# A change to a kernel

A Trainium2 kernel in raw Bass. Each change is traced through the code before it is run; then its result is given, and at the end why.

## The inputs

From the reference program:

~~~python
kernel_name = 'mk_seq_postln_d1_jaxref_r4_95c1f3'
~~~

The reference program's inputs, by name, type and shape:

~~~text
L0_attn_x: float32 [8, 1024, 256]
L0_attn_w_q: float32 [256, 256]
L0_attn_s_q: float32 []
L0_attn_b_q: float32 [256]
L0_attn_w_k: float32 [256, 256]
L0_attn_s_k: float32 []
L0_attn_b_k: float32 [256]
L0_attn_w_v: float32 [256, 256]
L0_attn_s_v: float32 []
L0_attn_b_v: float32 [256]
L0_attn_w_o: float32 [256, 256]
L0_attn_s_o: float32 []
L0_attn_b_o: float32 [256]
L0_ffn_w_gate: float32 [704, 256]
L0_ffn_w_up: float32 [704, 256]
L0_ffn_w_down: float32 [256, 704]
~~~

## The kernel

This version passes the check below. Parts that the changes do not touch are left out, as marked.

~~~python
import itertools
import math
from contextlib import ExitStack
from dataclasses import dataclass
from typing import Callable
import concourse.bass as bass
from concourse import mybir
F32 = mybir.dt.float32
F32R = mybir.dt.float32r
BF16 = mybir.dt.bfloat16
ALU = mybir.AluOpType
ACT = mybir.ActivationFunctionType
AX = mybir.AxisListType
P = 128
BANK = 512
NB, S, H = 8, 1024, 256
T = NB * S
NH, D = 16, 16
I = 704
BLK = 16
HC = H // P
GH = 4
NG = NH // GH
AV = 32
GP = GH // 2
HALF = P // 2
PARTS_Q = (0, 0, 1)
PARTS_K = (0, 1, 0)
SLOTS = len(PARTS_Q)
DV = D + 1
NTILES = T // P
KR = SLOTS * D
KM = KR + 2
SCORE_ORDER = (1, 3, 0, 2)
ALONE_ORDER = (1, 0, 3, 2)
# ... lines 36 to 41 stand in the diff
SB = 16
MU = GH * (S // P)
AHEAD = 6
LEAD = 2 * AHEAD
BQ = 32
ARRIVED = 16 * 2 * (P // BQ)
# ... lines 48 to 64 left out
class At:
    def __init__(self, r, k, unroll):
        self.r, self.k, self.u = r, k, unroll
    def plus(self, d):
        return At(self.r, self.k + d, self.u)
    def lin(self, a, c=0):
        return a * self.k + c if self.r is None else self.r * (a * self.u) + (a * self.k + c)
    def slot(self, n):
        return self.k % n
    def turn(self, n, a, c=0):
        if self.r is None:
            return a * (self.k // n) + c
        return self.r * (a * (self.u // n)) + (a * (self.k // n) + c)
    def ok(self, n):
        return self.r is not None or 0 <= self.k < n
# ... lines 80 to 88 left out
def wait(eng, sem, n):
    if isinstance(n, int):
        if n > 0:
            eng.wait_ge(sem, n)
    else:
        assert n.min_val > 0
        eng.wait_ge(sem, n)
class Chain:
    def __init__(self, eng, sem, per_step, i):
        self.eng, self.sem, self.n, self.per, self.i = eng, sem, 0, per_step, i
# ... lines 99 to 106 left out
def max_column(u):
    half, pair, t = max_tile_at(u)
    return (half * GP + pair) * (S // P) + t
class MaximaOut:
    def __init__(self, turned_rows, mrow, turned, parted, arrived):
        self.turned_rows, self.mrow, self.turned, self.parted, self.arrived = turned_rows, mrow, turned, parted, arrived
    def turn(self, nc, dve, negmax, i):
        wait(dve, self.parted, i.lin(2))
        nc.vector.transpose(self.turned_rows[:, :], negmax[:, i.slot(RING)]).then_inc(self.turned, 1)
    def part(self, nc, pool, i):
        pool.wait_ge(self.turned, i.lin(1, 1))
        wait(pool, self.arrived, i.lin(ARRIVED))
# ... lines 119 to 122 left out
    def into_stack(self, sp, qs, i):
        sp.wait_ge(self.parted, i.lin(2, 2))
        for part in range(2):
            rows = qs[KR + part:P:HALF, i.slot(RING)].bitcast(F32).rearrange("a j (t b q) -> a (j t) b q", b=P // BQ,
                                                                             q=BQ)
            for b in range(P // BQ):
                sp.dma_start(rows[:, :, b, :], self.mrow[b * BQ:(b + 1) * BQ, part].bitcast(F32)
                             ).then_inc(self.arrived, 16)
def build(nc, x, w_q, s_q, b_q, w_k, s_k, b_k, w_v, s_v, b_v, w_o, s_o, b_o, w_gate, w_up, w_down, out):
    x_tok = x.rearrange("b s h -> (b s) h")
    out_tok = out.rearrange("b s h -> (b s) h")
# ... lines 134 to 139 stand in the diff
        local = lambda inner: lambda name, shape, dt=F32: inner.enter_context(nc.sbuf_tensor(name, shape, dt))
        ps = ctx.enter_context(nc.psum_tensor("ps", [P, 8, BANK], F32))
        ident = sb("ident", [P, P])
        wT = sb("wT", [P, 2, HC, H])
        s_all = sb("s_all", [P, 4])
        b_col = sb("b_col", [P, 2, HC])
        b_row = sb("b_row", [P, 2, H])
        amax_w = sb("amax_w", [P, 3, 8 * H // BLK])
        rcp_w = sb("rcp_w", [P, 3, 8 * H // BLK])
        numbers = sb("numbers", [P, 4])
        qs = sb("qs", [P, RING, GP, S], F32R)
        ks = sb("ks", [P, RING, GP, S], F32R)
# ... lines 152 to 155 left out
        craw = sb("craw", [P, QH, BANK])
        sums = sb("sums", [GH * SB, QH, BANK // SB])
        maxima_out = MaximaOut(turned_rows, mrow, sem("mrow_turned"), sem("mrow_parted"), sem("mrow_in"))
        qk_stored = [sem(f"qk_stored{j}") for j in range(2)]
        craw_ready = sem("craw_ready")
# ... lines 161 to 168 stand in the diff
        ffn_w_in = [sem(f"ffn_w_in{j}") for j in range(3)]
        qk_float = sem("qk_float")
        v_ready = sem("v_ready")
        wt_psum = sem("wt_psum")
        wt_ready = sem("wt_ready")
        wt_split = sem("wt_split")
        scales_done = sem("scales_done")
        with ExitStack() as inner:
            sbi = local(inner)
            vals = sbi("vals", [P, NTILES, NH, DV])
            first = project(nc, sbi, sem, x_tok, (w_q, w_k, w_v, w_o), (s_q, s_k, s_v, s_o), (b_q, b_k, b_v, b_o),
# ... lines 180 to 187 stand in the diff
        room = sb("room", [P, PR * GH * BANK])
        fq = sb("fq", [P, 3 * 4 * H])
        wd = sb("wd", [P, HC, I])
# ... lines 191 to 202 stand in the diff
            def _(sp):
                first.sync(sp)
                second.sync(sp)
                third.sync(sp, range(TILES_RUN))
# ... lines 207 to 226 left out
def project(nc, sb, sem, x_tok, ws, ss, bs, ffn_ws, amax_w, rcp_w, scales_done, qk_dram, vals, ps, ident, wT, s_all, b_col, b_row, numbers, weights_in,
            qk_consts_in, vo_consts_in, qs, ks, stack_in, negmax, maxima_out, qk_stored, qk_float, v_ready):
    C = BANK
    NCH = T // C
    TJ = C // P
# ... lines 232 to 235 left out
    MX, QK, VV = 2, 4, 6
# ... lines 237 to 240 left out
    xin = sb("xin", [P, 2, TJ, H])
# ... lines 242 to 255 left out
    x_in = [sem(f"x_in{j}") for j in range(2)]
# ... lines 257 to 274 left out
    def unit_at(u):
        group, n = divmod(u, MU)
# ... lines 277 to 284 left out
        return (At(None, k, 2) for k in range(NCH))
    def load_chunk(eng, i):
        eng.dma_start(xin[:, i.slot(2)], x_tok[bass.ds(i.lin(C), C), :].rearrange("(j p) h -> p j h", p=P)
                      ).then_inc(x_in[i.slot(2)], 16)
    def sync(sp):
# ... lines 290 to 306 left out
        def stage_weights(job):
            if job is None:
                return
            wait(sp, scales_done, 3 * job)
            src = (ffn_ws[2].rearrange("(c p) i -> p c i", p=P) if job == 2
                   else ffn_ws[job].rearrange("(j p) h -> p j h", p=I // 8))
            dst = staged(job).rearrange("p (c i) -> p c i", c=src.shape[1])
            sp.dma_start(dst, src).then_inc(stage_in, 16)
        for i in chunks():
# ... lines 316 to 319 left out
            for m in range(4):
                sp.wait_ge(qk_split, i.lin(4, m + 1))
                half = qk_dram[m // 2].rearrange("t b (c p) n -> b c p t n", p=P)
                half = half[bass.ds(i.turn(2, 1), 1), m % 2, :, :, i.slot(2) * C:(i.slot(2) + 1) * C]
                sp.dma_start(half.rearrange("b p t n -> (b p) t n"),
                             parts[:, i.slot(2), m].bitcast(F32)).then_inc(qk_stored[i.slot(2)], 16)
    def gpsimd(pool):
# ... lines 327 to 334 left out
        for m in range(2, 4):
            pool.dma_start(s_all[:, m:m + 1], ss[m].partition_broadcast(P)).then_inc(vo_consts_in, 16)
            pool.dma_start(b_row[:, m - 2], bs[m].partition_broadcast(P)).then_inc(vo_consts_in, 16)
        pool.wait_ge(ident_ready, 1)
        nc.gpsimd.memset(vals[:, 0:LAST, :, D:DV], 1.0).then_inc(v_ones, 1)
        for n, value in enumerate((EPS, -0.5, 1e-12, FLAT)):
            nc.gpsimd.memset(numbers[:, n:n + 1], value).then_inc(numbers_ready, 1)
        pool.wait_ge(v_ones, 1)
        pool.wait_ge(numbers_ready, 4)
        for half in range(2):
# ... lines 345 to 348 left out
        nc.gpsimd.memset(vals[:, LAST:, :, D:DV], 1.0).then_inc(v_ones, 1)
        maxima_out.part(nc, pool, At(None, 0, RING))
    def tensor(pe):
        def weights_by_input(m):
# ... lines 353 to 355 left out
            for c in range(HC):
                for o in range(HC):
                    last = nc.tensor.transpose(ps[:, w_bank(m), c * H + o * P:c * H + (o + 1) * P],
                                               w_nat[:, m, o, c * P:(c + 1) * P], ident[:, :])
            last.then_inc(wT_psum, 1)
        def transpose_x(i):
            pe.wait_ge(x_in[i.slot(2)], i.turn(2, 16, 16))
            wait(pe, xT_ready, i.lin(1))
            for c in range(HC):
                for j in range(TJ):
                    last = nc.tensor.transpose(ps[:, c, j * P:(j + 1) * P],
                                               xin[:, i.slot(2), j, c * P:(c + 1) * P], ident[:, :])
            last.then_inc(xT_psum, 1)
        def max_unit(i, k):
# ... lines 370 to 372 left out
            group, t, pair, bank = unit_at(u)
            if u % MU == 0:
                pe.wait_ge(stack_in[group], LOADS)
            wait(pe, max_read, u)
            for half in range(2):
                rows = slice(half * HALF, half * HALF + KR)
                last = nc.tensor.matmul(ps[:, MX + half, :], qs[rows, group, pair, t * P:(t + 1) * P],
                                        ks[rows, group, pair, bank * BANK:(bank + 1) * BANK],
                                        start=True, stop=True)
            last.then_inc(max_psum, 1)
        def queries_and_keys(i, m):
            wait(pe, qk_float, i.lin(4, m - 1))
            for n, (a, b) in enumerate(PROJECTED):
# ... lines 386 to 388 left out
                for c in range(HC):
                    last = nc.tensor.matmul(ps[:, QK + m % 2, :], wqk[:, a, m // 2, c, (m % 2) * P:(m % 2 + 1) * P],
                                            x_half[:, i.slot(2), c, :], start=n == 0 and c == 0,
                                            stop=n == len(PROJECTED) - 1 and c == HC - 1)
            last.then_inc(qk_psum, 1)
        def values(i, j):
            if j % 2 == 0:
                wait(pe, v_ready, i.lin(2, j // 2 - 1))
            for c in range(HC):
                last = nc.tensor.matmul(ps[:, VV + j // 2, (j % 2) * H:(j % 2 + 1) * H],
                                        xT[:, i.slot(2), c, j * P:(j + 1) * P], wT[:, 0, c, :],
                                        start=c == 0, stop=c == HC - 1)
            if j % 2 == 1:
                last.then_inc(v_psum, 1)
# ... lines 403 to 439 left out
    def scalar(act):
        def copy_xT(i):
# ... lines 442 to 444 left out
            wait(act, v_psum, i.lin(2, -2))
            nc.scalar.activation(xh[:, i.slot(2)], ps[:, 0:2, :], ACT.Copy).then_inc(xh_ready, 1)
            nc.scalar.activation(xT[:, i.slot(2)], ps[:, 0:2, :], ACT.Copy).then_inc(xT_ready, 1)
        def copy_weights(m):
            act.wait_ge(wT_psum, m + 1)
            dst = wqk[:, 0, m] if m < 2 else wT[:, m - 2]
            nc.scalar.activation(dst, ps[:, w_bank(m), :].rearrange("p (c o) -> p c o", c=HC),
                                 ACT.Copy).then_inc(wT_ready, 1)
        def copy_qk(i, m):
            act.wait_ge(qk_psum, i.lin(4, m + 1))
            wait(act, qk_split, i.lin(4, m - 1))
# ... lines 456 to 465 left out
        for i in chunks():
# ... lines 467 to 470 left out
            wait(act, qk_stored[i.slot(2)], i.turn(2, 64))
# ... lines 472 to 480 left out
    def vector(dve):
        def take_max(i, k):
            u = units(i)[k]
            if u is not None:
                group, t, pair, bank = unit_at(u)
# ... lines 486 to 489 left out
        def whole_max(group, tiles, done):
            whole, first, second = (a.rearrange("p (h t) -> p h t", t=S // P)[:, :, 0:tiles]
                                    for a in (negmax[:, group], halfmax[:, group, 0], halfmax[:, group, 1]))
            dve.wait_ge(max_read, done)
# ... lines 494 to 507 left out
        def weight_scales(job):
# ... lines 509 to 516 left out
            nc.vector.tensor_scalar(amax_w[0:np_, job, 0:nb], amax_w[0:np_, job, 0:nb], 1.0 / 6.0, 1e-12,
                                    ALU.mult, ALU.max).then_inc(scales_done, 1)
            dve.wait_ge(scales_done, 3 * job + 2)
            nc.vector.reciprocal(rcp_w[0:np_, job, 0:nb], amax_w[0:np_, job, 0:nb]).then_inc(scales_done, 1)
        def values(i, n):
            dve.wait_ge(v_psum, i.lin(2, n + 1))
            for j in (2 * n, 2 * n + 1):
                last = nc.vector.scalar_tensor_tensor(
# ... lines 525 to 528 left out
            last.then_inc(v_ready, 1)
# ... lines 530 to 559 left out
def ffn_weight_jobs(wgu, wd):
    np_ = wgu.shape[0]
    return [(wgu[:, 0].rearrange("p j (n e) -> p (j n) e", e=BLK), np_, 8 * H // BLK),
            (wgu[:, 1].rearrange("p j (n e) -> p (j n) e", e=BLK), np_, 8 * H // BLK),
            (wd[:, :, :].rearrange("p c (n e) -> p (c n) e", e=BLK), P, HC * I // BLK)]
def invert_sums(nc, dve, i, sums, craw_stored, rden_ready):
    for qh in range(QH):
        dve.wait_ge(craw_stored[qh], i.lin(32, 32))
    nc.vector.reciprocal(sums[:, :, :], sums[:, :, :]).then_inc(rden_ready, 1)
def store_rden(sp, i, rden_dram, sums, rden_ready, rden_stored):
    sp.wait_ge(rden_ready, i.lin(1, 1))
    n = i.lin(1)
# ... lines 572 to 589 stand in the diff
    part = (PARTS_Q, PARTS_K)[side][j]
    for half in range(2):
        src = groups[part, bass.ds(i.lin(1), 1), half].rearrange("x d j n -> (x d) j n")
        at = half * HALF + j * D
        eng.dma_start(stack[at:at + D, n].bitcast(F32), src).then_inc(stack_in[n], 16)
def load_stacks(eng, i, qk_dram, qs, ks, stack_in):
    for side, stack in enumerate((qs, ks)):
        for j in range(len(PARTS_Q)):
# ... lines 598 to 604 stand in the diff
    SRING = 3
    MX, SC, PV = 0, 4, 7
    WB = I // 8
    FQ_PER_GROUP = 8
    FQ_STEPS = 6 * (2 * len(MIDS) + 5)
    prob = room[:, :].rearrange("p (r h n) -> p r h n", r=PR, h=GH)
    wgu = sb("wgu", [WB, 2, 8, H])
    max_psum = sem("max_psum")
    max_read = sem("max_read")
    score_psum = sem("score_psum")
# ... lines 615 to 620 stand in the diff
        eng.wait_ge(v_ready, 2 * (T // BANK))
    BARE = (NGR - 1) * ST - AHEAD
    BARE_BANKS = (0, 2, 3, 4)
    WT = 5
    PIECES = 2
    FILL_PE = {(NGR - 1) * ST + 2: (1, 0), (NGR - 1) * ST + 3: (1, 1),
               (NGR - 1) * ST + 6: (2, 0), (NGR - 1) * ST + 7: (2, 1)}
    FILL_ACT = {(NGR - 1) * ST + 6: (1, 1), (NGR - 1) * ST + 8: (2, 2), (NGR - 1) * ST + 11: (2, 1)}
    def number(i, s):
        return i.k * ST + s
# ... lines 631 to 648 left out
        return (At(None, k, RING) for k in range(-1, NGR))
    def maxima(i, s):
        if s < ST - AHEAD:
            return i.plus(1), 2 * (s + AHEAD)
        return i.plus(2), 2 * (s - (ST - AHEAD))
    def sync(sp):
        projections_done(sp)
        def store(i, qh):
            sp.wait_ge(craw_ready, i.lin(QH, qh + 1))
            n = i.lin(1)
            sp.dma_start(ctx_dram[bass.ds(n % NG, 1), :, bass.ds((n // NG) * S + qh * BANK, BANK)]
                         .rearrange("a p n -> (a p) n"), craw[:, qh]).then_inc(craw_stored[qh], 16)
            if qh == 0:
# ... lines 662 to 667 stand in the diff
                load_stacks(sp, i.plus(2), qk_dram, qs, ks, stack_in)
            if i.k == 0:
                for j in range(2):
                    sp.dma_start(wgu[:, j], ffn_ws[j].rearrange("(j p) h -> p j h", p=WB)).then_inc(ffn_w_in[j], 16)
# ... lines 672 to 689 stand in the diff
        def max_due(i, u):
            if u == 0:
                pe.wait_ge(stack_in[i.slot(RING)], i.turn(RING, LOADS, LOADS))
            wait(pe, max_read, item[i.k, u] - 1)
        def max_bank(i, u, bank):
            half, pair, t = max_tile_at(u)
            rows = slice(half * HALF, half * HALF + KR)
            return nc.tensor.matmul(ps[:, MX + 2 * (item[i.k, u] % 2) + bank, :],
                                    qs[rows, i.slot(RING), pair, t * P:(t + 1) * P],
                                    ks[rows, i.slot(RING), pair, bank * BANK:(bank + 1) * BANK],
                                    start=True, stop=True)
        def score_tile(i, s, n):
# ... lines 702 to 704 left out
            wait(pe, prob_ready, i.lin(ST * GH, scores_due(i, s, n)))
# ... lines 706 to 710 left out
            qh, kt = divmod(s, KT)
            pair, half = divmod(score_order(i, s)[n], 2)
# ... lines 713 to 717 left out
        def max_and_scores(j, u, ahead, first):
            if j is not None:
                max_due(j, u)
            for bank in range(QH):
                if j is not None:
                    last = max_bank(j, u, bank)
                    if bank == QH - 1:
                        last.then_inc(max_psum, 1)
                if ahead is not None:
                    score_tile(*ahead, first + bank)
        def values(i, s, half):
            qh, kt = divmod(s, KT)
            cols = slice(half * BANK // 2, (half + 1) * BANK // 2)
            if half == 0:
                pe.wait_ge(prob_ready, i.lin(ST * GH, (s + 1) * GH))
                if kt == 0:
                    wait(pe, craw_ready, i.lin(QH, qh))
                if i.k == 0 and s == 0:
                    pe.wait_ge(v_ready, 2 * (T // BANK))
            for h in range(GH):
                last = nc.tensor.matmul(ps[h * AV:h * AV + DV, PV, cols],
# ... lines 739 to 741 left out
            if half == 1:
                last.then_inc(pv_done, 1)
        def weights_across(n):
# ... lines 745 to 750 left out
            if piece == 0:
                wait(pe, wt_split, u)
            for j in range(4 * piece, 4 * piece + 4):
                last = nc.tensor.transpose(ps[:, WT + j // 4, (j % 4) * WB:(j % 4 + 1) * WB],
                                           wgu[:, m, j, c * P:(c + 1) * P], ident[0:WB, 0:WB])
            if piece == PIECES - 1:
                last.then_inc(wt_psum, 1)
# ... lines 758 to 782 left out
        for half in range(2):
            values(At(None, NGR - 1, RING), ST - 1, half)
    def scalar(act):
        def exps(i, s, tiles):
            wait(act, pv_done, i.lin(ST, s - (PR - 1)))
            for n in tiles:
                act.wait_ge(score_psum, i.lin(ST * GH, s * GH + n + 1))
                nc.scalar.activation(prob[:, prob_slot(i, s), score_order(i, s)[n], :],
                                     ps[:, score_bank(i, s, n), :],
                                     ACT.Exp, scale=float(D) ** -0.5).then_inc(prob_ready, 1)
        def copy_values(i, qh):
            act.wait_ge(pv_done, i.lin(ST, (qh + 1) * KT))
            wait(act, craw_stored[qh], i.lin(32))
            nc.scalar.activation(craw[:, qh], ps[:, PV, :], ACT.Copy).then_inc(craw_ready, 1)
        for i in groups():
            for s in range(ST):
                j, t = (i.plus(1), 0) if s == ST - 1 else (i, s + 1)
                before, qh = (i, s // KT - 1) if s else (i.plus(-1), QH - 1)
# ... lines 801 to 812 left out
    def vector(dve):
        def weights_across(u):
            m, c = divmod(u, HC)
            dve.wait_ge(wt_psum, u + 1)
# ... lines 817 to 819 left out
            nc.vector.tensor_copy(high, across).then_inc(wt_ready, 1)
            dve.wait_ge(wt_ready, u + 1)
            nc.vector.tensor_tensor(low, across, high.bitcast(F32), ALU.subtract).then_inc(wt_split, 1)
        for i in groups():
            if i.k < 0:
                continue
            for s in range(ST):
# ... lines 827 to 832 left out
                for u in (first, first + 1):
# ... lines 834 to 839 left out
                    if s == ST - AHEAD and u == 0 and i.ok(NGR - 1):
                        dve.wait_ge(max_read, item[i.k + 1, MU - 1] + 1)
                        maxima_out.turn(nc, dve, negmax, i.plus(1))
        fill.vector(dve, range(FILL))
    def gpsimd(pool):
        n = [0]
        group = [1]
        def link(ins):
            n[0] += 1
            ins.then_inc(fq_chain, 1)
# ... lines 850 to 858 stand in the diff
        for job in range(3):
            pool.wait_ge(ffn_w_in[job], 16)
        for job, half in itertools.product(range(3), range(2)):
            w, np_, nb = ffn_weight_jobs(wgu, wd)[job]
            nb = nb // 2
            blocks = slice(half * nb, (half + 1) * nb)
            w = w[:, blocks]
            norm, mag, tmp = (f[0:np_, 0:nb * BLK].rearrange("p (n e) -> p n e", e=BLK) for f in fq)
            rcp = rcp_w[0:np_, job, blocks].unsqueeze(2).to_broadcast([np_, nb, BLK])
            scale = amax_w[0:np_, job, blocks].unsqueeze(2).to_broadcast([np_, nb, BLK])
            link(nc.gpsimd.tensor_tensor(norm, w, rcp, ALU.mult))
            link(nc.gpsimd.tensor_scalar(w, norm, 0.0, 2.0, ALU.is_gt, ALU.mult))
            link(nc.gpsimd.tensor_tensor(norm, norm, norm, ALU.mult))
            for m, (mid, gain) in enumerate(MIDS):
                dst = mag if m == 0 else tmp
                link(nc.gpsimd.tensor_scalar(dst, norm, mid * mid, gain, ALU.is_gt, ALU.mult))
                if m:
                    link(nc.gpsimd.tensor_tensor(mag, mag, tmp, ALU.add))
            link(nc.gpsimd.tensor_tensor(w, w, mag, ALU.mult))
            link(nc.gpsimd.tensor_tensor(w, w, mag, ALU.subtract))
            link(nc.gpsimd.tensor_tensor(w, w, scale, ALU.mult))
        assert n[0] == FQ_STEPS
        while group[0] < NGR:
            next_maxima()
    return Programs(sync, gpsimd, tensor, scalar, vector)
# ... lines 884 to 891 stand in the diff
    centre = sb("centre", [P, 2, 2])
    bend_of_x = sb("bend_of_x", [P, H])
    bend_of_h = sb("bend_of_h", [P, I])
    xm = sb("xm", [P, H], BF16)
    xqT = sb("xqT", [P, 2, HC, P], F32R)
    blocks = sb("blocks", [P, 2, 3, NBH + NBX])
    hm = sb("hm", [P, 2, I], BF16)
    hg = sb("hg", [P, I])
# ... lines 900 to 915 stand in the diff
            at = taken[0]
            taken[0] = at + math.prod(shape)
            part = room[:, at:taken[0]]
# ... lines 919 to 925 stand in the diff
    x1 = take(U, H)
    xn = take(H)
    xg = take(H)
    xq = take(H)
    take = takes(room)
    sg = take(I)
# ... lines 932 to 938 stand in the diff
    sems = {name: sem(name) for name in names}
    stored = [sem(f"stored{j}") for j in range(2)]
    x_across = ps[:, HT + 1, H:2 * H]
    def due(eng, name, n):
        wait(eng, sems[name], min(n, NT) if isinstance(n, int) else n)
# ... lines 944 to 964 stand in the diff
                sp.dma_start(out_tok[bass.ds(t.lin(P), P), :], fin[:, t.slot(2)]
                             ).then_inc(stored[t.slot(2)], 16)
        for j in range(2):
            sp.wait_ge(stored[j], 16 * (NT // 2))
    def part_of(t, c):
        return slice(0, P) if c < IC - 1 else slice(t.slot(2) * HALF, (t.slot(2) + 1) * HALF)
    def across(t, c):
        if c < IC - 1:
            return slice(0, P), slice(c * P, (c + 1) * P)
# ... lines 974 to 984 stand in the diff
        def gate_and_up(t):
            due(pe, "xqT_ready", t.lin(1, 1))
            due(pe, "h_made", t.lin(1))
            for n0 in range(0, 2 * I, BANK):
                n1 = min(n0 + BANK, 2 * I)
                for n, (a, b) in enumerate(PRODUCTS):
                    for c in range(HC):
                        last = nc.tensor.matmul(ps[:, GU + n0 // BANK, 0:n1 - n0], xqT[:, a, c, :],
                                                wguT[:, b, c, n0:n1], start=n == 0 and c == 0,
                                                stop=n == len(PRODUCTS) - 1 and c == HC - 1)
                if n0 < I <= n1:
                    last.then_inc(sems["gate_psum"], 1)
            last.then_inc(sems["up_psum"], 1)
        def h_by_width(t):
            due(pe, "hq_ready", t.lin(1, 1))
            for c in (4, 5, 0, 1, 2, 3):
                rows, columns = across(t, c)
                last = nc.tensor.transpose(ps[rows, HT + c // 4, (c % 4) * P:(c % 4 + 1) * P],
                                           hq[:, columns], ident[:, :])
                if c in (3, IC - 1):
                    last.then_inc(sems["hT_psum"], 1)
        def wd_across(n):
            pe.wait_ge(wt_ready, 2 * HC + n)
            for c in (2 * n, 2 * n + 1):
                for tile in range(1 if c < IC - 1 else 2):
                    rows, columns = across(At(None, tile, U), c)
                    if tile == 1:
                        pe.wait_ge(craw_ready, QH * NGR)
                    for o in range(HC):
                        last = nc.tensor.transpose(
                            ps[rows, DN[tile], (c % 2) * H + o * P:(c % 2) * H + (o + 1) * P],
                            wd[:, o, columns], ident[:, :])
            last.then_inc(wt_psum, 1)
        def down(t):
            due(pe, "z_used", t.lin(1, -1))
            if t.k == 0:
                pe.wait_ge(wt_ready, 2 * HC + IC // 2)
            for c in (4, 0, 1, 2, 3):
                if c in (4, 0):
                    pe.wait_ge(sems["hT_ready"], t.lin(2, 1 if c == 4 else 2))
                last = nc.tensor.matmul(ps[:, DN[t.slot(2)], 0:H], hT[:, c, :], wdT[:, c, :],
                                        start=c == 4, stop=False)
            last.then_inc(sems["dn_read"], 1)
# ... lines 1028 to 1033 left out
        def x1_by_width(t):
            due(pe, "xq_ready", t.lin(1, 1))
            due(pe, "xqT_ready", t.lin(1))
            wait(pe, sems["hT_ready"], min(t.lin(2, 1 - 2 * 3), 2 * NT))
            for c in range(HC):
                last = nc.tensor.transpose(x_across[:, c * P:(c + 1) * P], xq[:, c * P:(c + 1) * P],
                                           ident[:, :])
            last.then_inc(sems["xt_psum"], 1)
        for i in each(ks):
            order = ((3, x1_by_width), (1, output_projection), (6, down), (3, gate_and_up), (5, h_by_width))
            if i.k == FILL:
                pe.wait_ge(wt_split, 2 * HC)
# ... lines 1046 to 1051 left out
    def scalar(act, ks, lags=range(9)):
# ... lines 1053 to 1057 left out
        def output(t):
            due(act, "rstd2_ready", t.lin(1, 1))
            shift(t, 1, "shift2_chain")
            wait(act, stored[t.slot(2)], t.turn(2, 16))
            nc.scalar.activation(fin[:, t.slot(2)], z[:, t.slot(2)], ACT.Identity, bias=centre[:, 1, 1:2],
                                 scale=rstd[:, 1, 1:2]).then_inc(sems["fin_ready"], 1)
        def x1_normal(t):
# ... lines 1065 to 1067 left out
            nc.scalar.activation(x1[:, t.slot(U)], y[:, :], ACT.Identity, bias=centre[:, 0, 1:2],
                                 scale=rstd[:, 0, 1:2]).then_inc(sems["x1_ready"], 1)
# ... lines 1070 to 1086 left out
        def bend_x(t):
# ... lines 1088 to 1092 left out
            nc.scalar.activation(xm[:, :], bend_of_x[:, :], ACT.Identity,
                                 bias=numbers[:, 3:4]).then_inc(sems["xm_ready"], 1)
        def bend_h(t):
# ... lines 1096 to 1101 left out
            nc.scalar.activation(hm[:, n], bend_of_h[:, :], ACT.Identity,
                                 bias=numbers[:, 3:4]).then_inc(sems["hm_ready"], 1)
        def copy_wd(n):
            act.wait_ge(wt_psum, 2 * HC + n + 1)
            whole = min(2, IC - 1 - 2 * n)
            last = nc.scalar.activation(wdT[:, 2 * n:2 * n + whole, :],
                                        ps[:, DN[0], 0:whole * H].rearrange("p (c o) -> p c o", o=H), ACT.Copy)
            for tile in range(0 if whole == 2 else 2):
                rows = part_of(At(None, tile, U), IC - 1)
                last = nc.scalar.activation(wdT[rows, IC - 1, :], ps[rows, DN[tile], H:2 * H], ACT.Copy)
            last.then_inc(wt_ready, 1)
# ... lines 1113 to 1124 left out
    def vector(dve, ks):
# ... lines 1126 to 1137 left out
        class Grid:
# ... lines 1139 to 1150 left out
            def add(self, bent):
                due(dve, bent, self.t.lin(1, 1))
                return nc.vector.tensor_tensor(self.norm, self.norm, self.magic, ALU.add)
        for i in each(ks):
            if i.k == RDEN_IN:
                invert_sums(nc, dve, At(None, NGR - 1, U), sums, craw_stored, rden_ready)
            t1, t2, t3, t4, t7 = (i.plus(-lag) for lag in (1, 2, 3, 4, 7))
# ... lines 1158 to 1169 left out
            if on3:
                due(dve, "xqT_high", t3.lin(1, 1))
                nc.vector.tensor_tensor(xqT[:, 1].rearrange("p c n -> p (c n)"), x_across,
                                        xqT[:, 0].rearrange("p c n -> p (c n)").bitcast(F32),
                                        ALU.subtract).then_inc(sems["xqT_ready"], 1)
            if on2 or on4:
                which = slice(0 if on4 else NBH, NBH + NBX if on2 else NBH)
                tops, scales, inverses = (blocks[:, i.slot(2), n, which] for n in range(3))
                scale(tops, scales)
                invert(scales, inverses)
            if on2:
                gx.divide().then_inc(sems["xn_ready"], 1)
            if on4:
# ... lines 1183 to 1192 stand in the diff
            if on2:
                gx.add("xm_ready").then_inc(sems["xsum_ready"], 1)
            if on1:
                due(dve, "stats1_ready", t1.lin(1, 1))
                due(dve, "rstd1_ready", t1.lin(1))
                nc.vector.bn_aggr(mv[:, 0], stats[:, 0]).then_inc(sems["mv1_ready"], 1)
            if on2:
                due(dve, "xsum_ready", t2.lin(1, 1))
                due(dve, "xq_ready", t2.lin(1))
                nc.vector.tensor_tensor(xg[:, :], xn[:, :], xm[:, :],
                                        ALU.subtract).then_inc(sems["xgrid_ready"], 1)
            if on7:
                due(dve, "dn_psum", t7.lin(1, 1))
                due(dve, "fin_ready", t7.lin(1, -1))
                nc.vector.tensor_tensor(z[:, t7.slot(2)], ps[:, DN[t7.slot(2)], 0:H], x1[:, t7.slot(U)],
                                        ALU.add).then_inc(sems["z_used"], 1)
            if on4:
                gh.add("hm_ready").then_inc(sems["hsum_ready"], 1)
            if on7:
                due(dve, "z_used", t7.lin(1, 1))
                nc.vector.bn_stats(stats[:, 1], z[:, t7.slot(2)]).then_inc(sems["stats2_ready"], 1)
            if on3:
# ... lines 1215 to 1217 left out
                nc.vector.tensor_tensor(h[:, :], sg[:, :], up, ALU.mult).then_inc(sems["h_made"], 1)
            if on7:
                due(dve, "stats2_ready", t7.lin(1, 1))
                due(dve, "fin_ready", t7.lin(1))
                nc.vector.bn_aggr(mv[:, 1], stats[:, 1]).then_inc(sems["mv2_ready"], 1)
    def gpsimd(pool, ks):
        def power(t, n, chain, name):
            link = Chain(pool, sems[chain], 1, t)
            link(nc.gpsimd.tensor_tensor(rstd[:, n, 0:1], mv[:, n, 1:2], numbers[:, 0:1], ALU.add))
            nc.gpsimd.tensor_tensor(rstd[:, n, 1:2], rstd[:, n, 0:1], numbers[:, 1:2],
# ... lines 1228 to 1246 stand in the diff
                due(pool, "x1_ready", t.lin(1))
                power(t, 0, "pow1_chain", "rstd1_ready")
            t = i.plus(-2)
            if t.ok(NT):
                due(pool, "xgrid_ready", t.lin(1, 1))
                due(pool, "xt_psum", t.lin(1))
                nc.gpsimd.tensor_tensor(xq[:, :].rearrange("p (n e) -> p n e", e=BLK),
                                        xg[:, :].rearrange("p (n e) -> p n e", e=BLK),
                                        xs[:, t.slot(2), 1].unsqueeze(2).to_broadcast([P, NBX, BLK]),
                                        ALU.mult).then_inc(sems["xq_ready"], 1)
            t = i.plus(-4)
            if t.ok(NT):
# ... lines 1259 to 1262 left out
                wait(pool, sems["hT_psum"], t.lin(2))
                nc.gpsimd.tensor_tensor(hq[:, :].rearrange("p (n e) -> p n e", e=BLK),
                                        hg[:, :].rearrange("p (n e) -> p n e", e=BLK),
                                        hs[:, t.slot(2), 1].unsqueeze(2).to_broadcast([P, NBH, BLK]),
                                        ALU.mult).then_inc(sems["hq_ready"], 1)
# ... lines 1268 to 1292 left out
~~~

## The check

Each version is built for the chip and then run in the instruction-level simulator with its race detector on. The run must end, and the outputs must be finite and agree with the reference within bounds. A version can fail by a data race, a semaphore race, a deadlock, NaN or inf, wrong values, a read of memory that it has not written, or a refusal by the build. The simulator fills memory that was never written with NaN and refuses most reads of bytes that still belong to an earlier tile.

## Change 1, to the kernel above

~~~diff
--- before.py
+++ after.py
@@ -36,6 +36,7 @@
 RING = 3
 PR = 3
 PAIRS = 3
+READY = (NB - 1) * S // P // 2
 LOADS = 16 * 4 * SLOTS
 NGR = NB * NG
 QH = S // BANK
@@ -134,6 +135,7 @@
     qk_dram = nc.dram_tensor("qk_parts", [2, 2, NB, H, S], F32, kind="Internal").ap()
     ctx_dram = nc.dram_tensor("ctx_raw", [NG, P, T], F32, kind="Internal").ap()
     rden_dram = nc.dram_tensor("rden", [NH, T], F32, kind="Internal").ap()
+    ready_dram = nc.dram_tensor("ready", [READY, P, 2 * HC * 2 * P], F32, kind="Internal").ap()
     with ExitStack() as ctx:
         sb = lambda name, shape, dt=F32: ctx.enter_context(nc.sbuf_tensor(name, shape, dt))
         sem = lambda name: ctx.enter_context(nc.semaphore(name))
@@ -161,8 +163,8 @@
         craw_stored = [sem(f"craw_stored{j}") for j in range(QH)]
         rden_ready = sem("rden_ready")
         rden_stored = sem("rden_stored")
-        c_in = [sem(f"c_in{j}") for j in range(PAIRS)]
-        x_in = [sem(f"x3_in{j}") for j in range(PAIRS)]
+        pair_in = [sem(f"pair_in{j}") for j in range(PAIRS)]
+        passing_stored = sem("passing_stored")
         weights_in = [sem(f"weights_in{j}") for j in range(4)]
         qk_consts_in = [sem(f"qk_consts_in{j}") for j in range(2)]
         vo_consts_in = sem("vo_consts_in")
@@ -180,8 +182,8 @@
                             (w_gate, w_up, w_down), amax_w, rcp_w, scales_done, qk_dram, vals, ps, ident, wT, s_all, b_col, b_row, numbers, weights_in, qk_consts_in,
                             vo_consts_in, qs, ks, stack_in, negmax, maxima_out, qk_stored, qk_float,
                             v_ready)
-        cin = sb("cin", [P, PAIRS, 2, HC, 2 * P])
-        xin = sb("xin3", [P, PAIRS, 2, H])
+        passing = sb("passing", [P, 3, HC, 2 * P])
+        pairs = sb("pairs", [P, PAIRS, 3, HC, 2 * P])
         wguT = sb("wguT", [P, 2, HC, 2 * I], F32R)
         wdT = sb("wdT", [P, (I + P - 1) // P, H])
         buffers = feed_buffers(sb)
@@ -191,12 +193,12 @@
         spare = sb("spare", [P, 1])
         third = feed(nc, sem, room, fq, buffers, x_tok, ctx_dram, rden_dram, out_tok, ps, ident, wT, s_all, b_row,
                      wguT, wd, wdT, wt_psum, wt_ready, wt_split, numbers, sums, craw_ready, craw_stored, rden_ready, rden_stored,
-                     cin, xin, c_in, x_in)
+                     ready_dram, pairs, pair_in, passing_stored)
         with ExitStack() as inner:
             second = attend(nc, local(inner), sem, room, qk_dram, vals, ctx_dram, rden_dram, ps, ident,
                             (w_gate, w_up, w_down), amax_w, rcp_w, scales_done, ffn_w_in, wguT, wdT, qs, ks, stack_in,
                             negmax, maxima_out, qk_stored, qk_float, v_ready, wt_ready, wt_split, craw, sums,
-                            craw_ready, craw_stored, rden_ready, rden_stored, x_tok, cin, xin, c_in, x_in,
+                            craw_ready, craw_stored, rden_ready, rden_stored, x_tok, ready_dram, passing, pairs, pair_in, passing_stored, b_row,
                             [fq[:, j * 4 * H:(j + 1) * 4 * H] for j in range(3)], wd, wt_psum, numbers, spare, third)
         with nc.Block() as block:
             @block.sync
@@ -572,18 +574,20 @@
     for qh in range(QH):
         dst = rden_dram[bass.ds((n % NG) * GH, GH), bass.ds((n // NG) * S + qh * BANK, BANK)]
         sp.dma_start(dst.rearrange("h (s n) -> h s n", s=SB), sums[:, qh]).then_inc(rden_stored, 16)
-def load_context(sp, i, ctx_dram, rden_dram, cin, c_in):
-    n = (i.k // 2) % PAIRS
+def load_raw(sp, p, x_tok, ctx_dram, rden_dram, dst, loaded):
     raw = ctx_dram.rearrange("(c g) (h a) t -> c (g h) a t", c=HC, a=AV)[:, :, 0:D, :]
     rden = rden_dram.rearrange("(c h) t -> c h t", c=HC)
+    tokens = bass.ds(p * 2 * P, 2 * P)
     for c in range(HC):
-        sp.dma_start(cin[:, n, 0, c], raw[c, :, :, bass.ds(i.lin(P), 2 * P)]).then_inc(c_in[n], 16)
-        sp.dma_start(cin[:, n, 1, c], rden[c, :, bass.ds(i.lin(P), 2 * P)].unsqueeze(1)
-                     .to_broadcast([NH // HC, D, 2 * P])).then_inc(c_in[n], 16)
-def load_x(sp, i, x_tok, xin, x_in):
-    n = (i.k // 2) % PAIRS
-    sp.dma_start(xin[:, n], x_tok[bass.ds(i.lin(P), 2 * P), :].rearrange("(j p) h -> p j h", p=P)
-                 ).then_inc(x_in[n], 16)
+        sp.dma_start(dst[:, 0, c], raw[c, :, :, tokens]).then_inc(loaded, 16)
+        sp.dma_start(dst[:, 2, c], rden[c, :, tokens].unsqueeze(1).to_broadcast([NH // HC, D, 2 * P])
+                     ).then_inc(loaded, 16)
+    sp.dma_start(dst[:, 1], x_tok[tokens, :].rearrange("(j p) h -> p j h", p=P)).then_inc(loaded, 16)
+def load_ready(sp, p, ready_dram, pairs, pair_in):
+    sp.dma_start(pairs[:, p % PAIRS, 0:2], ready_dram[p].rearrange("p (a c n) -> p a c n", a=2, c=HC)
+                 ).then_inc(pair_in[p % PAIRS], 16)
+def pair_loads(p):
+    return sum(16 if q < READY else 80 for q in range(p % PAIRS, p + 1, PAIRS))
 def load_stack(eng, i, side, j, qk_dram, stack, stack_in):
     n = i.slot(RING)
     groups = qk_dram[side].rearrange("t b (g j a d) n -> t (b g) a d j n", d=D, a=2, j=GP)
@@ -598,7 +602,7 @@
             load_stack(eng, i, side, j, qk_dram, stack, stack_in)
 def attend(nc, sb, sem, room, qk_dram, vals, ctx_dram, rden_dram, ps, ident, ffn_ws, amax_w, rcp_w,
            scales_done, ffn_w_in, wguT, wdT, qs, ks, stack_in, negmax, maxima_out, qk_stored, qk_float, v_ready, wt_ready, wt_split, craw, sums,
-           craw_ready, craw_stored, rden_ready, rden_stored, x_tok, cin, xin, c_in, x_in, fq, wd,
+           craw_ready, craw_stored, rden_ready, rden_stored, x_tok, ready_dram, passing, pairs, pair_in, passing_stored, b_row, fq, wd,
            wt_psum, numbers, spare, fill):
     KT = S // P
     ST = QH * KT
@@ -615,6 +619,8 @@
     prob_ready = sem("prob_ready")
     pv_done = sem("pv_done")
     fq_chain = sem("fq_chain")
+    passing_in = sem("passing_in")
+    passing_ready = sem("passing_ready")
     def projections_done(eng):
         for j in range(2):
             eng.wait_ge(qk_stored[j], 64 * (T // BANK // 2))
@@ -662,6 +668,17 @@
                 wait(sp, rden_stored, i.lin(16 * QH))
             sp.dma_start(sums[:, qh], craw[D:P:AV, qh, :].rearrange("h (s n) -> h s n", s=SB)
                          ).then_inc(craw_stored[qh], 16)
+        def load_passing(p):
+            done = (p // (NG) + 1) * NG
+            for qh in range(QH):
+                sp.wait_ge(craw_stored[qh], 32 * done)
+            sp.wait_ge(rden_stored, 16 * QH * done)
+            wait(sp, passing_stored, 16 * p)
+            load_raw(sp, p, x_tok, ctx_dram, rden_dram, passing, passing_in)
+        def store_passing(p):
+            sp.wait_ge(passing_ready, 2 * (p + 1))
+            sp.dma_start(ready_dram[p].rearrange("p (a c n) -> p a c n", a=2, c=HC), passing[:, 0:2]
+                         ).then_inc(passing_stored, 16)
         for i in groups():
             if i.ok(NGR - 2):
                 wait(sp, pv_done, i.lin(ST))
@@ -672,18 +689,18 @@
                 sp.dma_start(wd[:, :, :], ffn_ws[2].rearrange("(c p) i -> p c i", p=P)).then_inc(ffn_w_in[2], 16)
             if i.plus(-1).ok(NGR):
                 store_rden(sp, i.plus(-1), rden_dram, sums, rden_ready, rden_stored)
+            if i.plus(-NG - 1).ok(READY):
+                store_passing(i.k - NG - 1)
             if i.ok(NGR):
                 store(i, 0)
+            if i.plus(-NG).ok(READY):
+                load_passing(i.k - NG)
             if i.ok(NGR - 1):
                 maxima_out.into_stack(sp, qs, i.plus(1))
             if i.k == NGR - 3:
-                for qh in range(QH):
-                    sp.wait_ge(craw_stored[qh], 32 * (NGR - NG))
-                sp.wait_ge(rden_stored, 16 * QH * (NGR - NG))
-                sp.wait_ge(pv_done, ST * (NGR - NG))
-                for n in range(0, 2 * PAIRS, 2):
-                    load_context(sp, At(None, n, 2), ctx_dram, rden_dram, cin, c_in)
-                    load_x(sp, At(None, n, 2), x_tok, xin, x_in)
+                sp.wait_ge(passing_stored, 16 * PAIRS)
+                for p in range(PAIRS):
+                    load_ready(sp, p, ready_dram, pairs, pair_in)
             if i.ok(NGR):
                 store(i, 1)
     def tensor(pe):
@@ -850,9 +867,18 @@
             pool.wait_ge(fq_chain, n[0])
             if n[0] % FQ_PER_GROUP == 0:
                 next_maxima()
+        def pass_pair(p):
+            pool.wait_ge(passing_in, 80 * (p + 1))
+            nc.gpsimd.tensor_tensor(passing[:, 0], passing[:, 0], passing[:, 2],
+                                    ALU.mult).then_inc(passing_ready, 1)
+            for j in range(2):
+                last = nc.gpsimd.tensor_tensor(passing[:, 1, j], passing[:, 1, j], b_row[:, 1], ALU.add)
+            last.then_inc(passing_ready, 1)
         def next_maxima():
             maxima_out.part(nc, pool, At(None, group[0], RING))
             group[0] += 1
+            if 0 <= group[0] - 2 - NG < READY:
+                pass_pair(group[0] - 2 - NG)
         next_maxima()
         projections_done(pool)
         pool.wait_ge(scales_done, 9)
@@ -884,8 +910,6 @@
 def feed_buffers(sb):
     IC = (I + P - 1) // P
     NBX, NBH = H // BLK, I // BLK
-    xb = sb("xb", [P, 2, H])
-    ctxT = sb("ctxT", [P, 2, HC, P])
     stats = sb("stats", [P, 2, 6])
     mv = sb("mv", [P, 2, 2])
     rstd = sb("rstd", [P, 2, 2])
@@ -900,16 +924,17 @@
     hq = sb("hq", [P, I])
     hT = sb("hT", [P, IC, P])
     fin = sb("fin", [P, 2, H])
-    return xb, ctxT, stats, mv, rstd, centre, bend_of_x, bend_of_h, xm, xqT, blocks, hm, hg, hq, hT, fin
+    return stats, mv, rstd, centre, bend_of_x, bend_of_h, xm, xqT, blocks, hm, hg, hq, hT, fin
 def feed(nc, sem, room, first_room, buffers, x_tok, ctx_dram, rden_dram, out_tok, ps, ident, wT, s_all, b_row, wguT, wd, wdT,
-         wt_psum, wt_ready, wt_split, numbers, sums, craw_ready, craw_stored, rden_ready, rden_stored, cin, xin, c_in, x_in):
+         wt_psum, wt_ready, wt_split, numbers, sums, craw_ready, craw_stored, rden_ready, rden_stored,
+         ready_dram, pairs, pair_in, passing_stored):
     NT = T // P
     IC = (I + P - 1) // P
     DN, WO, HT, GU = (0, 7), 1, 2, 4
     U = 7
     NBX, NBH = H // BLK, I // BLK
     RDEN_IN, RDEN_OUT = 6, 8
-    RDEN_DUE = NT - S // P - 2 * PAIRS
+    RAW = 2 * READY
     def takes(room):
         taken = [0]
         def take(*shape):
@@ -919,7 +944,7 @@
             return part if len(shape) == 1 else part.rearrange("p (a b) -> p a b", a=shape[0])
         return take
     take = takes(first_room)
-    (xb, ctxT, stats, mv, rstd, centre, bend_of_x, bend_of_h, xm, xqT, blocks, hm, hg, hq, hT, fin) = buffers
+    (stats, mv, rstd, centre, bend_of_x, bend_of_h, xm, xqT, blocks, hm, hg, hq, hT, fin) = buffers
     hs, xs = blocks[:, :, :, 0:NBH], blocks[:, :, :, NBH:NBH + NBX]
     grids = [0]
     y = take(H)
@@ -932,7 +957,7 @@
     h = take(I)
     hn = take(2, I)
     z = take(2, H)
-    names = ("xb_ready ctxT_ready wo_psum wo_used mv1_ready rstd1_ready "
+    names = ("xb_ready ctx_ready wo_psum wo_used mv1_ready rstd1_ready "
              "x1_ready xsum_ready xgrid_ready xq_ready xt_psum xqT_high xqT_ready xn_ready xm_ready xbend_ready hn_ready hm_ready hbend_ready gate_psum up_psum silu_ready h_made "
              "hsum_ready hgrid_ready hq_ready hT_psum hT_ready dn_read dn_psum z_used mv2_ready rstd2_ready fin_ready "
              "stats1_ready stats2_ready grid_chain pow1_chain pow2_chain shift1_chain shift2_chain").split()
@@ -944,21 +969,27 @@
     def each(ks):
         return (At(None, k, U) for k in ks)
     def sync(sp, ks):
-        def load(i):
-            due(sp, "ctxT_ready", i.lin(1, 2 - 2 * PAIRS))
-            load_context(sp, i, ctx_dram, rden_dram, cin, c_in)
-            due(sp, "xb_ready", i.lin(1, 2 - 2 * PAIRS))
-            load_x(sp, i, x_tok, xin, x_in)
+        def load(t):
+            p = t.k // 2
+            due(sp, "wo_used", t.lin(1, 2 - 2 * PAIRS))
+            if p < READY:
+                if p == PAIRS:
+                    sp.wait_ge(passing_stored, 16 * (READY - 1))
+                if p == READY - 1:
+                    sp.wait_ge(passing_stored, 16 * READY)
+                load_ready(sp, p, ready_dram, pairs, pair_in)
+            else:
+                if p == READY:
+                    for qh in range(QH):
+                        sp.wait_ge(craw_stored[qh], 32 * NGR)
+                    sp.wait_ge(rden_stored, 16 * QH * NGR)
+                load_raw(sp, p, x_tok, ctx_dram, rden_dram, pairs[:, p % PAIRS], pair_in[p % PAIRS])
         for i in each(ks):
             if i.k == RDEN_OUT:
                 store_rden(sp, At(None, NGR - 1, U), rden_dram, sums, rden_ready, rden_stored)
             t = i.plus(2 * (PAIRS - 1))
             if i.k % 2 == 0 and i.k > 0 and t.ok(NT):
                 load(t)
-            if i.k == RDEN_DUE:
-                for qh in range(QH):
-                    sp.wait_ge(craw_stored[qh], 32 * NGR)
-                sp.wait_ge(rden_stored, 16 * QH * NGR)
             t = i.plus(-8)
             if t.ok(NT):
                 due(sp, "fin_ready", t.lin(1, 1))
@@ -974,11 +1005,15 @@
         return slice(0, part_of(t, c).stop), slice(I - part_of(t, c).stop, I)
     def tensor(pe, ks, cs=range(HC)):
         def output_projection(t):
+            pair, half = t.k // 2, t.k % 2
             if 0 in cs:
-                due(pe, "ctxT_ready", t.lin(1, 1))
+                if t.k < RAW:
+                    pe.wait_ge(pair_in[pair % PAIRS], pair_loads(pair))
+                else:
+                    pe.wait_ge(sems["ctx_ready"], t.k - RAW + 1)
                 due(pe, "wo_used", t.lin(1))
             for c in cs:
-                last = nc.tensor.matmul(ps[:, WO, 0:H], ctxT[:, t.slot(2), c, :], wT[:, 1, c, :],
+                last = nc.tensor.matmul(ps[:, WO, 0:H], pairs[:, pair % PAIRS, 0, c, half * P:(half + 1) * P], wT[:, 1, c, :],
                                         start=c == 0, stop=c == HC - 1)
             if HC - 1 in cs:
                 last.then_inc(sems["wo_psum"], 1)
@@ -1183,10 +1218,14 @@
                 gh.divide().then_inc(sems["hn_ready"], 1)
             if on1:
                 due(dve, "wo_psum", t1.lin(1, 1))
-                due(dve, "xb_ready", t1.lin(1, 1))
+                pair, half = t1.k // 2, t1.k % 2
+                if t1.k < RAW:
+                    dve.wait_ge(pair_in[pair % PAIRS], pair_loads(pair))
+                else:
+                    dve.wait_ge(sems["xb_ready"], t1.k - RAW + 1)
                 due(dve, "x1_ready", t1.lin(1))
                 nc.vector.scalar_tensor_tensor(out=y[:, :], in0=ps[:, WO, 0:H], scalar=s_all[:, 3:4],
-                                               in1=xb[:, t1.slot(2)], op0=ALU.mult,
+                                               in1=pairs[:, pair % PAIRS, 1, half], op0=ALU.mult,
                                                op1=ALU.add).then_inc(sems["wo_used"], 1)
                 due(dve, "wo_used", t1.lin(1, 1))
                 nc.vector.bn_stats(stats[:, 0], y[:, :]).then_inc(sems["stats1_ready"], 1)
@@ -1228,19 +1267,13 @@
                                     ALU.pow).then_inc(sems[name], 1)
             link.close()
         for i in each(ks):
-            if i.ok(NT):
-                n = i.slot(2)
-                pair, half = (i.k // 2) % PAIRS, i.k % 2
-                pool.wait_ge(c_in[pair], i.turn(2 * PAIRS, 32 * HC, 32 * HC))
-                due(pool, "wo_psum", i.lin(1, -1))
-                raw, rcp = (cin[:, pair, part, :, half * P:(half + 1) * P] for part in range(2))
-                nc.gpsimd.tensor_tensor(ctxT[:, n], raw, rcp,
-                                        ALU.mult).then_inc(sems["ctxT_ready"], 1)
-            if i.ok(NT):
-                pool.wait_ge(x_in[pair], i.turn(2 * PAIRS, 16, 16))
-                due(pool, "wo_used", i.lin(1, -1))
-                nc.gpsimd.tensor_tensor(xb[:, i.slot(2)], xin[:, pair, half], b_row[:, 1],
-                                        ALU.add).then_inc(sems["xb_ready"], 1)
+            if RAW <= i.k < NT:
+                pair, half = i.k // 2, i.k % 2
+                pool.wait_ge(pair_in[pair % PAIRS], pair_loads(pair))
+                raw, rcp = (pairs[:, pair % PAIRS, part, :, half * P:(half + 1) * P] for part in (0, 2))
+                nc.gpsimd.tensor_tensor(raw, raw, rcp, ALU.mult).then_inc(sems["ctx_ready"], 1)
+                with_b = pairs[:, pair % PAIRS, 1, half]
+                nc.gpsimd.tensor_tensor(with_b, with_b, b_row[:, 1], ALU.add).then_inc(sems["xb_ready"], 1)
             t = i.plus(-1)
             if t.ok(NT):
                 due(pool, "mv1_ready", t.lin(1, 1))
~~~

### Trace

1. Hunks in order.
- `READY = (NB - 1) * S // P // 2` is 7 * 1024 / 128 / 2 = 28. `ready_dram` is [28, 128, 1024].
- `c_in` and `x_in` become `pair_in[0..2]` and `passing_stored`.
- `cin`, `xin` become `passing` [P,3,HC,256] and `pairs` [P,3,3,HC,256].
- `load_context`/`load_x` become `load_raw` (five DMAs, 80), `load_ready` (one DMA, 16) and `pair_loads`.
- `attend` gains `passing_in`, `passing_ready`, `load_passing` and `store_passing` on SP, and `pass_pair` on the pool engine.
- The prefetch at `i.k == NGR - 3` now reads `ready_dram` for pairs 0..2.
- `xb` and `ctxT` go. `RDEN_DUE` goes and `RAW = 56` comes.
- In `feed`, the SP `load` fills `pairs`, and PE `output_projection`, DVE `y` and the pool products read it.

2. Space and overlays. `vals` was the first tensor of a closed inner stack, and `passing` is allocated straight after that stack closes, so it can lie on the start of `vals`. One token tile of `vals` is 16*17*4 = 1088 B. `passing` is 6144 B, inside tiles 0..5, all batch 0. Is batch 0 finished with at the first load? `load_passing(0)` runs at k=4 and waits `craw_stored[qh]` for 128. That follows `craw_ready` of group 3, whose copy waited for `pv_done` of group 3. Closed by that chain.

3. `pairs` is 18432 B, up to byte 24576, in tiles of batches 0..2. It is first written at k=29, long after those groups: `wait(sp, pv_done, i.lin(ST))` at k=29 covers groups 0..28. `wguT` (22528 B) ends at 47104 and `wdT` (6144 B) at 53248, while batch 7 begins at 56*1088 = 60928. `blocks` begins near 59744, and only its slot 1, third plane, passes 60928. Its first write there is the DVE pass for i=3. That pass first meets `due(dve, "xqT_high", ...)` for tile 0, which needs `x1_by_width`. With the fill table stopping at iteration 2, that comes after the last `values`. The value of `FILL` is not printed; no conflict is shown.

4. Waits in `load_passing(p)` at k=p+4. For p=0: `done` is 4, `craw_stored` 128, `rden_stored` 128. `store_rden(3)` is issued earlier in the same iteration k=4. Could group 4's increments from `store(4, 0)` meet the 128 early? SP had already passed `rden_ready` for group 3, and `invert_sums` waits for both `craw_stored` at 128 before that. So the count was full before group 4's DMAs. For p=4 at k=8, `done` is 8 and `store_rden(7)` was issued in k=8. For p=27 at k=31, `done` is 28. All reachable.

5. Reuse of `passing`. `wait(sp, passing_stored, 16 * p)` before load p, and `store_passing(p-1)` is issued earlier in the same iteration. The store waits `passing_ready >= 2p`. Pool writes two increments per pair: the product, then the second add. The first add carries none, but the Trainium skill's PSUM page says GpSimd's queue is strict FIFO, and both adds use the same 128 partitions, so each core does its first add before its share of the second. The increment fires after all eight cores finish. Closed. Operands are all SBUF, legal for this engine.

6. Pool order for a middle trip. `next_maxima` with `group[0]` = g runs `part(g)`, sets `group[0]` to g+1, then tries pair g+1-2-4 = g-5. So pair 0 follows `part(5)`, whose turn is made in k=4, where SP has issued `load_passing(0)` before `into_stack(5)`. SP at k=5 waits `passing_ready` 2, which needs only `part(5)` and the k=4 load. No cycle there. Pair 10 follows `part(15)`, loaded at k=14, stored at k=15. Good.

7. Last trips on the pool. `while group[0] < NGR: next_maxima()` has its last call at `group[0]` = 31. It runs `part(31)`, makes `group[0]` 32 and calls `pass_pair(32 - 2 - 4)` = `pass_pair(26)`. Then the loop ends, and `return Programs(...)` follows directly. Who passes pair 27? It needs `group[0]` = 33 after the increment. No printed line does it, and the hunks add no other call.

8. Last trips on SP. `groups()` returns k in `range(-1, NGR)`, so -1..31. `i.plus(-NG - 1).ok(READY)` at k=31 is pair 26: `store_passing(26)`. Pair 27 would need k=32. `load_passing(k - NG)` at k=31 is pair 27, so that load is issued and `passing_in` reaches 2240. The loop ends with `store(i, 1)` and `def tensor(pe)` follows at once. Only `store_passing` increments `passing_stored`, and it runs for p=0..26: final value 27*16 = 432.

9. Consumers of that count. Prefetch at k=29 waits 48, met. In `feed`, `load(t)` for p=3 waits `16 * (READY - 1)` = 432, met by store 26. For p=27, t.k is 54 and i.k is 50: `sp.wait_ge(passing_stored, 16 * READY)` asks for 448. The count stays at 432, so SP stops there for ever. `TILES_RUN` is not printed, but it must cover the 64 output tiles.

10. Does anything in `feed` fail before that? Pair 3 overwrites slot 0 after `due(sp, "wo_used", t.lin(1, 2 - 2 * PAIRS))` = 6-4 = 2, so DVE has read tiles 0 and 1; PE read them before `wo_psum`. `pair_loads(0)` = 16, `pair_loads(3)` = 32, `pair_loads(27)` = 160, matching one 16 per load on slot 0. The load of pair 3 is issued only after `wo_used` 2, which implies the first 16 was seen, so increments do not mix. `scalar_tensor_tensor` has one PSUM and one SBUF tensor. Closed.

11. After SP stops, pair 27 never enters `pairs[:, 0]`. PE's projection for tile 54 waits `pair_in[0] >= 160`, sees 144, and stalls. DVE then waits for `wo_psum`, and later output tiles never finish. Raw pairs 28..31 are never loaded either.

12. Weighing. The missing pass and store of pair 27 is certain on every schedule: 432 against 448. No earlier race or build fault was established; the overlay on `vals` is the other risky place and its printed chains close. The forecast is a hang near SP's iteration 50 of the final phase.

Verdict before the run: it deadlocks (chance of passing: 3 in 100).

### Result

The version deadlocked.

~~~text
DeadlockException: Deadlock detected!
simulate(): machine quiescent with 8 timeline(s) still parked — deadlock:
  Core 0: SP is stuck at I-1667 (DMACopy, kernel.py:587): passing_stored (Sem116) is 432 and must be >= 448. Everything found on this core that adds to it has run; SP I-1512 (DMACopy, kernel.py:680) is the last in program order.
  Core 0: PL is stuck at I-3138 (EventSemaphore, just before kernel.py:1265): mv1_ready (Sem158) is 51 and must be >= 52. DVE I-31779 (BNStatsAggregate, kernel.py:1237) would add 1, but comes 2 instructions after I-31776, where DVE is stuck; 12 more instructions would add to it.
  Core 0: DVE is stuck at I-31776 (TensorTensor, kernel.py:1188): xm_ready (Sem168) is 50 and must be >= 51. ACT I-26554 (Activation, kernel.py:1128) would add 1, but comes 3 instructions after I-26549, where ACT is stuck; 13 more instructions would add to it.
  Core 0: PE is stuck at I-18470 (EventSemaphore, just before kernel.py:1074): xq_ready (Sem163) is 50 and must be >= 51. PL I-3144 (TensorTensor, kernel.py:1286) would add 1, but comes 4 instructions after I-3138, where PL is stuck; 13 more instructions would add to it.
  Core 0: ACT is stuck at I-26549 (Activation, kernel.py:1097): stored0 (Sem195) is 336 and must be >= 352. SP I-1669 (DMACopy, kernel.py:996) would add 16, but comes 1 instruction after I-1667, where SP is stuck; 10 more instructions would add to it.
~~~

## Trying a fix

Steps 7 to 9 found this: `passing_stored` at 432 against 448 in the message is the missing store of pair 27, and the wait is `16 * READY`. The repair tried here supplies pair 27's pass and its store, each after its engine's loop.

~~~diff
--- before.py
+++ after.py
@@ -704,4 +704,5 @@
             if i.ok(NGR):
                 store(i, 1)
+        store_passing(READY - 1)
     def tensor(pe):
         def max_due(i, u):
@@ -907,4 +908,5 @@
         while group[0] < NGR:
             next_maxima()
+        pass_pair(READY - 1)
     return Programs(sync, gpsimd, tensor, scalar, vector)
 def feed_buffers(sb):
~~~

`load_passing(27)` at k=31 already brings `passing_in` to 2240; the added pass makes `passing_ready` 56 and the added store makes `passing_stored` 448. That load waits for 432, so store 27 cannot mix into the earlier counts. Pool's pass needs nothing from the final phase, so no cycle appears. The raw pairs 28 to 31 run for the first time; their counts 224, 192+... per slot follow `pair_loads`, and their reuse follows `wo_used`. Left-out lines remain a small risk. Chance of passing: 88 in 100.

The patched version deadlocked.

~~~text
DeadlockException: Deadlock detected!
simulate(): machine quiescent with 52 timeline(s) still parked — deadlock:
  core 0 I-1514: parked on SemWait { wait: SyncWait { sync_type: semaphore, id: 108, ant_name: Some("craw_ready"), wait_mode: sem_ge_imm, wait_value: Some(63), wait_reg: None }, receive_overhead_ns: 0 }
  core 0 I-16116: parked on DeviceAcquire { device: Engine { engine: PE, component: WAIT_STAGE }, role: OTHER, parts: DeviceParts { mask: 65535, mode: 0 } }
  core 0 I-16116: parked on SemWait { wait: SyncWait { sync_type: semaphore, id: 200, ant_name: Some("prob_ready"), wait_mode: sem_ge_imm, wait_value: Some(2017), wait_reg: None }, receive_overhead_ns: 29 }
  core 0 I-16118: parked on DeviceAcquire { device: Engine { engine: PE, component: WAIT_STAGE }, role: OTHER, parts: DeviceParts { mask: 65535, mode: 0 } }
[cut]
~~~

### A second try, on top of the first

The first cause stands, but its patch fell short: the pass it added closes a cycle. The cut message shows SP waiting for `craw_ready` 63, which is `store(31, 0)`, and PE for `prob_ready` 2017 = 31 * 64 + 33, the first tile of step 8 in group 31. Pool's `pass_pair(27)` needs `load_passing(27)`, which SP issues only after that store. `FILL_ACT` gives ACT final-phase work at step 6, likely waiting for Pool's `rstd1_ready`, which now comes after the pass; the cut hides ACT's and Pool's waits. The load needs only groups 0 to 27 and store 26, so the repair issues it ahead of the store. That frees Pool before group 31's first half is copied.

~~~diff
--- before.py
+++ after.py
@@ -692,8 +692,8 @@
             if i.plus(-NG - 1).ok(READY):
                 store_passing(i.k - NG - 1)
+            if i.plus(-NG).ok(READY):
+                load_passing(i.k - NG)
             if i.ok(NGR):
                 store(i, 0)
-            if i.plus(-NG).ok(READY):
-                load_passing(i.k - NG)
             if i.ok(NGR - 1):
                 maxima_out.into_stack(sp, qs, i.plus(1))
~~~

At k=31 the load now waits for `craw_stored` 896, `rden_stored` 896 and `passing_stored` 432, all from DMAs already issued, so Pool's last pass no longer depends on group 31. For k=4 the wait for 128 still covers the last use of batch 0 in `vals`. SP still needs `rden_ready` 31 first, likely made early in group 31. The raw pairs 28 to 31, never yet run, are the remaining risk. Chance of passing: 85 in 100.

The patched version passed the check.

The patch cures the fault in the simulator, and the version was not run on a chip. Every pair below `READY` keeps its early pass; the first-half store now queues behind the load's waits in each iteration with a load. The run does not confirm the guessed `rstd1_ready` wait, which also rests on left-out lines: those of ACT's loop and those that put Pool's final-phase work after the pass. In the first try "so no cycle appears" was false, as the run of the first patch showed: it looked at the waits of the pass itself and not at `store(31, 0)`, which stood ahead of its load. "224, 192+..." should read 224, 224, 240 and 304. "no longer depends on group 31" goes too far: SP still takes `store_rden` of group 30 first, and that waits for `rden_ready` 31, which the try itself places early in group 31.

## Why change 1 failed

A lagged pipeline needs as many trips of its later stages as of its first. Here the load lags by `NG` iterations and the pass and store come one trip later, so a loop that ends at `NGR - 1` leaves the final pair loaded only. Before the change no product of the context lagged in this way: the final phase made each tile's product itself, tile by tile, from the raw context. `store_rden` did lag by one iteration, but its last trip was supplied after the loop, under `if i.k == RDEN_OUT:`. A chip would hang too, since no instruction in the code supplies the missing 16.

The first repair showed a second rule. A trip added after one engine's loop delays all that follows it in that engine's program, so what it waits for must not lie behind work that needs those later instructions. SP issues its instructions in program order, so the load's place relative to `store(i, 0)` is part of that dependency.

The trace in hindsight. Steps 7 to 9 decided it.

Step 11 is false: "PE's projection for tile 54 waits `pair_in[0] >= 160`, sees 144, and stalls. DVE then waits for `wo_psum`". PE stopped earlier, on `xq_ready` 50 against 51. DVE stopped on `xm_ready` 50 against 51, behind ACT, which waited for `stored0` 352.

Step 3 is false in "only its slot 1, third plane, passes 60928": the last bytes of slot 1's second plane pass it too. The ordering argument given there covers them equally.

Step 3 also rested on the unprinted `FILL`, and step 9 on the unprinted `TILES_RUN`. The message settles that SP reaches the wait for pair 27, and the run of the patched version reported no conflict on the overlay.

Step 6 follows Pool only through middle trips. With a last pass added, the work that the final phase places inside group 31 also counts. That the first try met it there is inferred, since the message is cut.

To carry over. When work is pipelined over a loop with a lag of several iterations, count what the last iteration actually completes in each engine's loop, and compare that with the constant the later waits use. Here a bound of 28 on pairs met loops that complete only 27. When the missing trip is added, follow its wait back through the other engines, since work already placed in the last group may need what now stands behind it.
